# Pad clearing at the start of the first graph-convolution layer, and which engines wait for which part of it

A Trainium2 kernel in raw Bass, reviewed for correctness before it was run.

## The reference

~~~python
import numpy as np
import jax
import jax.numpy as jnp
def _softmax(x, axis=-1):
    return jax.nn.softmax(x, axis=axis)
def _gelu(x):
    return jax.nn.gelu(x, approximate=True)
def _silu(x):
    return jax.nn.silu(x)
def _sigmoid(x):
    return jax.nn.sigmoid(x)
def _layernorm(x, axis=-1, eps=1e-05):
    m = jnp.mean(x, axis=axis, keepdims=True)
    v = jnp.var(x, axis=axis, keepdims=True)
    return (x - m) / jnp.sqrt(v + eps)
def _scatter_add(tgt, idx, src, axis=0):
    return tgt.at[idx].add(src)
def _segment_sum(src, seg, n):
    return jax.ops.segment_sum(src, seg, n)
kernel_name = 'mk_gps_d1_gnn_r8_eb946f'
def setup_inputs(seed: int=0):
    np.random.seed(seed)
    _w = jnp.asarray
    def _rec_inputs():
        import jax
        import jax.numpy as jnp
        _gk = jax.random.key(seed)
        x = -0.0003713 + 1 * jax.random.normal(jax.random.fold_in(_gk, 1), (6250, 256), jnp.float32)
        _s = jax.random.randint(jax.random.fold_in(_gk, 2), (100000,), 0, 6250, jnp.int32)
        _d = jax.random.randint(jax.random.fold_in(_gk, 3), (100000,), 0, 6250, jnp.int32)
        _loop = jnp.arange(6250, dtype=jnp.int32)
        src = jnp.concatenate([_s, _d, _loop])
        dst = jnp.concatenate([_d, _s, _loop])
        _o = jnp.argsort(dst, stable=True)
        src = src[_o]
        dst = dst[_o]
        return (x, src, dst)
    x, src, dst = _rec_inputs()
    def _L0_gnn_setup():
        import jax, jax.numpy as jnp
        import numpy as np
        N_NODES = 6250
        N_EDGES = 200000
        D_IN = 256
        D_HID = 256
        def _gcn_norm(edge_index, num_nodes):
            loops = jnp.arange(num_nodes, dtype=edge_index.dtype)
            src = jnp.concatenate([edge_index[0], loops])
            dst = jnp.concatenate([edge_index[1], loops])
            ones = jnp.ones_like(src, dtype=jnp.float32)
            deg = jax.ops.segment_sum(ones, dst, num_segments=num_nodes)
            dinv = jnp.where(deg > 0, jax.lax.rsqrt(deg), 0.0)
            norm = dinv[src] * dinv[dst]
            return (src, dst, norm)
        def _gcn_layer(x, W, b, src, dst, norm, num_nodes):
            h = x @ W
            msg = h[src] * norm[:, None]
            agg = jax.ops.segment_sum(msg, dst, num_segments=num_nodes)
            return agg + b
        key = jax.random.key(seed)
        k_x, k_e, k_w1, k_w2 = jax.random.split(key, 4)
        glorot = lambda k, fi, fo: jax.random.uniform(k, (fi, fo), jnp.float32, -jnp.sqrt(6.0 / (fi + fo)), jnp.sqrt(6.0 / (fi + fo)))
        return {'x': jax.random.normal(k_x, (N_NODES, D_IN), jnp.float32), 'edge_index': jax.random.randint(k_e, (2, N_EDGES), 0, N_NODES, jnp.int64), 'W1': glorot(k_w1, D_IN, D_HID), 'b1': jnp.zeros((D_HID,), jnp.float32), 'W2': glorot(k_w2, D_HID, D_HID), 'b2': jnp.zeros((D_HID,), jnp.float32)}
    _L0_gnn_all = _L0_gnn_setup()
    _L0_gnn_in = {k: v for k, v in _L0_gnn_all.items() if k in ('W1', 'b1', 'W2', 'b2')}
    del _L0_gnn_all
    def _L0_mix_setup():
        import math
        import jax, jax.numpy as jnp
        import numpy as np
        EPS_DIV = 1e-07
        EPS_NORM = 1e-12
        def _l2_normalize(x, axis):
            n = jnp.sqrt(jnp.sum(x * x, axis=axis, keepdims=True))
            return x / jnp.maximum(n, EPS_NORM)
        key = jax.random.key(seed)
        ks = jax.random.split(key, 5)
        b, N, C = (8, 512, 256)
        x = jax.random.normal(ks[0], (b, N, C), dtype=jnp.float32)
        W_qkv = jax.random.normal(ks[1], (C, 3 * C), dtype=jnp.float32) * (1.0 / math.sqrt(C))
        b_qkv = jax.random.normal(ks[2], (3 * C,), dtype=jnp.float32) * 0.02
        W_out = jax.random.normal(ks[3], (C, C), dtype=jnp.float32) * (1.0 / math.sqrt(C))
        b_out = jax.random.normal(ks[4], (C,), dtype=jnp.float32) * 0.02
        return {'x': x, 'W_qkv': W_qkv, 'b_qkv': b_qkv, 'W_out': W_out, 'b_out': b_out}
    _L0_mix_all = _L0_mix_setup()
    _L0_mix_in = {k: v for k, v in _L0_mix_all.items() if k in ('W_qkv', 'b_qkv', 'W_out', 'b_out')}
    del _L0_mix_all
    def _L0_ffn_setup():
        import jax, jax.numpy as jnp
        import numpy as np
        DIM = 256
        H = 8
        D = 64
        G = 64
        INNER = H * D
        SCALE = D ** (-0.5)
        key = jax.random.key(seed)
        ks = jax.random.split(key, 12)
        B, N = (4, 2048)
        x = jax.random.normal(ks[0], (B, N, DIM), dtype=jnp.float32)
        s = lambda fan_in: 1.0 / np.sqrt(fan_in)
        W_fx = jax.random.normal(ks[1], (DIM, INNER), dtype=jnp.float32) * s(DIM)
        b_fx = jnp.zeros((INNER,), dtype=jnp.float32)
        W_x = jax.random.normal(ks[2], (DIM, INNER), dtype=jnp.float32) * s(DIM)
        b_x = jnp.zeros((INNER,), dtype=jnp.float32)
        A = jax.random.normal(ks[3], (G, D), dtype=jnp.float32)
        Q, _ = jnp.linalg.qr(A.T)
        W_slice = Q[:, :G].astype(jnp.float32)
        b_slice = jnp.zeros((G,), dtype=jnp.float32)
        W_q = jax.random.normal(ks[4], (D, D), dtype=jnp.float32) * s(D)
        W_k = jax.random.normal(ks[5], (D, D), dtype=jnp.float32) * s(D)
        W_v = jax.random.normal(ks[6], (D, D), dtype=jnp.float32) * s(D)
        W_out = jax.random.normal(ks[7], (INNER, DIM), dtype=jnp.float32) * s(INNER)
        b_out = jnp.zeros((DIM,), dtype=jnp.float32)
        temperature = jnp.ones((1, H, 1, 1), dtype=jnp.float32) * 0.5
        return {'x': x, 'W_fx': W_fx, 'b_fx': b_fx, 'W_x': W_x, 'b_x': b_x, 'W_slice': W_slice, 'b_slice': b_slice, 'W_q': W_q, 'W_k': W_k, 'W_v': W_v, 'W_out': W_out, 'b_out': b_out, 'temperature': temperature}
    _L0_ffn_all = _L0_ffn_setup()
    _L0_ffn_in = {k: v for k, v in _L0_ffn_all.items() if k in ('W_fx', 'b_fx', 'W_x', 'b_x', 'W_slice', 'b_slice', 'W_q', 'W_k', 'W_v', 'W_out', 'b_out', 'temperature')}
    del _L0_ffn_all
    return {'x': x, 'src': src, 'dst': dst, 'L0_gnn_W1': _L0_gnn_in['W1'], 'L0_gnn_b1': _L0_gnn_in['b1'], 'L0_gnn_W2': _L0_gnn_in['W2'], 'L0_gnn_b2': _L0_gnn_in['b2'], 'L0_mix_W_qkv': _L0_mix_in['W_qkv'], 'L0_mix_b_qkv': _L0_mix_in['b_qkv'], 'L0_mix_W_out': _L0_mix_in['W_out'], 'L0_mix_b_out': _L0_mix_in['b_out'], 'L0_ffn_W_fx': _L0_ffn_in['W_fx'], 'L0_ffn_b_fx': _L0_ffn_in['b_fx'], 'L0_ffn_W_x': _L0_ffn_in['W_x'], 'L0_ffn_b_x': _L0_ffn_in['b_x'], 'L0_ffn_W_slice': _L0_ffn_in['W_slice'], 'L0_ffn_b_slice': _L0_ffn_in['b_slice'], 'L0_ffn_W_q': _L0_ffn_in['W_q'], 'L0_ffn_W_k': _L0_ffn_in['W_k'], 'L0_ffn_W_v': _L0_ffn_in['W_v'], 'L0_ffn_W_out': _L0_ffn_in['W_out'], 'L0_ffn_b_out': _L0_ffn_in['b_out'], 'L0_ffn_temperature': _L0_ffn_in['temperature']}
def reference(x, src, dst, L0_gnn_W1, L0_gnn_b1, L0_gnn_W2, L0_gnn_b2, L0_mix_W_qkv, L0_mix_b_qkv, L0_mix_W_out, L0_mix_b_out, L0_ffn_W_fx, L0_ffn_b_fx, L0_ffn_W_x, L0_ffn_b_x, L0_ffn_W_slice, L0_ffn_b_slice, L0_ffn_W_q, L0_ffn_W_k, L0_ffn_W_v, L0_ffn_W_out, L0_ffn_b_out, L0_ffn_temperature):
    import jax
    import jax.numpy as jnp
    def _L0_gnn_ref(x, edge_index, W1, b1, W2, b2):
        import jax, jax.numpy as jnp
        import numpy as np
        N_NODES = 6250
        N_EDGES = 200000
        D_IN = 256
        D_HID = 256
        def _gcn_norm(edge_index, num_nodes):
            loops = jnp.arange(num_nodes, dtype=edge_index.dtype)
            src = jnp.concatenate([edge_index[0], loops])
            dst = jnp.concatenate([edge_index[1], loops])
            ones = jnp.ones_like(src, dtype=jnp.float32)
            deg = jax.ops.segment_sum(ones, dst, num_segments=num_nodes)
            dinv = jnp.where(deg > 0, jax.lax.rsqrt(deg), 0.0)
            norm = dinv[src] * dinv[dst]
            return (src, dst, norm)
        def _gcn_layer(x, W, b, src, dst, norm, num_nodes):
            h = x @ W
            msg = h[src] * norm[:, None]
            agg = jax.ops.segment_sum(msg, dst, num_segments=num_nodes)
            return agg + b
        num_nodes = x.shape[0]
        src, dst, norm = _gcn_norm(edge_index, num_nodes)
        z = jax.nn.relu(_gcn_layer(x, W1, b1, src, dst, norm, num_nodes))
        z = jax.nn.relu(_gcn_layer(z, W2, b2, src, dst, norm, num_nodes))
        return z
    def _L0_mix_ref(x, W_qkv, b_qkv, W_out, b_out):
        import math
        import jax, jax.numpy as jnp
        import numpy as np
        EPS_DIV = 1e-07
        EPS_NORM = 1e-12
        def _l2_normalize(x, axis):
            n = jnp.sqrt(jnp.sum(x * x, axis=axis, keepdims=True))
            return x / jnp.maximum(n, EPS_NORM)
        b, N, C = x.shape
        qkv = x @ W_qkv + b_qkv
        q, k, v = jnp.split(qkv, 3, axis=2)
        q = q - jnp.mean(q, axis=2, keepdims=True)
        k = k - jnp.mean(k, axis=2, keepdims=True)
        q2 = q * q
        k2 = k * k
        q2s = jnp.sum(q2, axis=2, keepdims=True)
        k2s = jnp.sum(k2, axis=2, keepdims=True)
        k2 = _l2_normalize(k2 / (k2s + EPS_DIV), axis=-2)
        q2 = _l2_normalize(q2 / (q2s + EPS_DIV), axis=-1)
        kv = jnp.einsum('bnc,bnd->bcd', k2, v)
        t2 = jnp.einsum('bnc,bcd->bnd', q2, kv) / math.sqrt(N)
        attn = v + t2
        return attn @ W_out + b_out
    def _L0_ffn_ref(x, W_fx, b_fx, W_x, b_x, W_slice, b_slice, W_q, W_k, W_v, W_out, b_out, temperature):
        import jax, jax.numpy as jnp
        import numpy as np
        DIM = 256
        H = 8
        D = 64
        G = 64
        INNER = H * D
        SCALE = D ** (-0.5)
        B, N, _ = x.shape
        fx_mid = (x @ W_fx + b_fx).reshape(B, N, H, D).transpose(0, 2, 1, 3)
        x_mid = (x @ W_x + b_x).reshape(B, N, H, D).transpose(0, 2, 1, 3)
        temp = jnp.clip(temperature, 0.1, 5.0)
        slice_weights = jax.nn.softmax((x_mid @ W_slice + b_slice) / temp, axis=-1)
        slice_norm = slice_weights.sum(axis=2)
        slice_token = jnp.einsum('bhnc,bhng->bhgc', fx_mid, slice_weights)
        slice_token = slice_token / (slice_norm[..., None] + 1e-05)
        q = slice_token @ W_q
        k = slice_token @ W_k
        v = slice_token @ W_v
        attn = jax.nn.softmax(jnp.einsum('bhgc,bhkc->bhgk', q, k) * SCALE, axis=-1)
        out_slice = jnp.einsum('bhgk,bhkc->bhgc', attn, v)
        out_x = jnp.einsum('bhgc,bhng->bhnc', out_slice, slice_weights)
        out_x = out_x.transpose(0, 2, 1, 3).reshape(B, N, INNER)
        return out_x @ W_out + b_out
    edge_index = jnp.stack([src, dst])
    xn = _layernorm(x, axis=-1)
    x = x + _L0_gnn_ref(xn, edge_index, L0_gnn_W1, L0_gnn_b1, L0_gnn_W2, L0_gnn_b2) + _L0_mix_ref(xn[None], L0_mix_W_qkv, L0_mix_b_qkv, L0_mix_W_out, L0_mix_b_out)[0]
    x = x + _L0_ffn_ref(_layernorm(x, axis=-1)[None], L0_ffn_W_fx, L0_ffn_b_fx, L0_ffn_W_x, L0_ffn_b_x, L0_ffn_W_slice, L0_ffn_b_slice, L0_ffn_W_q, L0_ffn_W_k, L0_ffn_W_v, L0_ffn_W_out, L0_ffn_b_out, L0_ffn_temperature)[0]
    return x
_drawn_inputs = setup_inputs
def setup_inputs(seed=0):
    import zlib
    import numpy as np
    out = dict(_drawn_inputs(seed))
    spreads = {'L0_gnn_b1': (0.0, 0.1),
     'L0_gnn_b2': (0.0, 0.1),
     'L0_ffn_b_fx': (0.0, 0.1),
     'L0_ffn_b_x': (0.0, 0.8),
     'L0_ffn_b_slice': (0.0, 2.0),
     'L0_ffn_b_out': (0.0, 0.1),
     'L0_ffn_temperature': (0.5, 0.6)}
    factors = {'L0_gnn_W1': 4.216,
     'L0_mix_b_out': 3.481,
     'L0_ffn_W_x': 8.0,
     'L0_ffn_W_slice': 8.0,
     'L0_ffn_W_q': 8.0,
     'L0_ffn_W_k': 8.0}
    for name, (base, spread) in spreads.items():
        noise = np.random.default_rng([zlib.crc32(name.encode()), seed]).standard_normal(out[name].shape)
        drawn = base * np.exp(spread * noise) if base else spread * noise
        out[name] = jnp.asarray(drawn.astype(out[name].dtype))
    for name, factor in factors.items():
        out[name] = (out[name] * factor).astype(out[name].dtype)
    return out
~~~

## The kernel before

This version failed with a data race:

~~~text
RaceCondition: Serialization hazard (Pool instruction with Q7 core 6 writing SBUF partitions 96-111 then Pool instruction with Q7 core 0 writing SBUF partitions 96-111): the earlier instruction is Pool instruction #99 and engine Pool is only synchronized with Pool instructions through #94 when the current instruction issues; two Q7 cores both reading, or both writing, the same 16 SBUF partitions at the same time can corrupt data and hang the Pool engine (seen on trn2 hardware). Make the Pool engine wait for the earlier instruction's completion before it issues the current one.
Earlier instruction:
I-3113 :  PL Memset out=[dt.float16@at_set+6525:[[12800, 128], [128, 50], [1, 3]]] mode=Const constant=0  update:S[pads_ready]++1
Current instruction:
I-3114 :  PL Memset out=[dt.float32@big_set+2457600:[[25600, 32], [1, 12800]]] mode=Const constant=0  update:S[pads_ready]++1
~~~

Parts that the change does not touch are left out, as marked.

~~~python
from contextlib import ExitStack
import concourse.bass as bass
from concourse import mybir
ALU = mybir.AluOpType
ACT = mybir.ActivationFunctionType
F32 = mybir.dt.float32
F16 = mybir.dt.float16
BF16 = mybir.dt.bfloat16
I32 = mybir.dt.int32
AX = mybir.AxisListType
RMAX = bass.bass_isa.ReduceOp.max
P = 128
def divisor(n):
    return max(d for d in range(1, P + 1) if n % d == 0)
def reached(t, least):
    return not isinstance(t, int) or t >= least
def within(t, end):
    return not isinstance(t, int) or t < end
def pipeline(engine, body, tiles, unroll, lead=0, lag=0):
    for t in range(-lead, 2 * unroll):
        body(t, t % unroll, t // unroll)
    rounds = (tiles - 1) // unroll
# ... lines 23 to 28 left out
def gps_layer(nc, x, src, dst, W1, b1, W2, b2, W_qkv, b_qkv, W_mo, b_mo,
              W_fx, b_fx, W_x, b_x, W_sl, b_sl, W_q, W_k, W_v, W_fo, b_fo, temp, out):
    N, C = x.shape
    E = src.shape[0]
    NT = 125
    T = N // NT
    WIN = 5
    WPT = NT // WIN
    NW = T * WPT
    CHUNKS = 2
    CAP = CHUNKS * P
    GW = 125
    G = NW // GW
    KC = T * WIN
    ROWL = divisor(E)
    ROWS = E // ROWL
    HP = divisor(ROWS)
    HC = ROWS // HP
    HEADS, D = 8, W_sl.shape[0]
    HG = HEADS * D
    CB = C // P
    HB = HG // P
    SH = 2048.0
    assert C == 256 and CB == 2 and D == 64 and HG == 512 and G * GW == NW and T * NT == N and T % 2 == 0
    assert 2 * KC <= 512 and E > CAP
    deg_dram = nc.dram_tensor("deg_scratch", (N,), F32, kind="Internal").ap()
    at_dram = nc.dram_tensor("at_scratch", (T, P, T * P), F16, kind="Internal").ap()
    base_dram = nc.dram_tensor("base_scratch", (N, C), F32, kind="Internal").ap()
    xT_dram = nc.dram_tensor("xT_scratch", (T, P, 2 * CB * NT), F32, kind="Internal").ap()
    wT_dram = nc.dram_tensor("wT_scratch", (T, P, HB * NT), F32, kind="Internal").ap()
    x1_dram = nc.dram_tensor("x1_scratch", (N, C), F32, kind="Internal").ap()
    h_dram = nc.dram_tensor("h_scratch", (N, C), F32, kind="Internal").ap()
    with ExitStack() as life:
        def sb(name, shape, dt=F32):
            return life.enter_context(nc.sbuf_tensor(name, shape, dt))
        def sem(name):
            return life.enter_context(nc.semaphore(name))
# ... lines 66 to 102 left out
        ps = life.enter_context(nc.psum_tensor("ps", [P, 8, 512], F32))
# ... lines 104 to 110 left out
        EXPONENT = 0x7F800000
# ... lines 112 to 120 left out
        AT_USED = 2 * CB * C + 2 * C + CB * C + 2 * C + CB * C + C + P // 2
# ... lines 122 to 126 left out
        with ExitStack() as stage:
# ... lines 128 to 179 left out
            NWL = 15
# ... lines 181 to 483 left out
        with ExitStack() as stage:
            RING = 4
# ... lines 486 to 770 left out
        NB = 4
# ... lines 772 to 829 left out
        BATCH = 10
        assert T % BATCH == 0
        BATCHES = T // BATCH
        e_nodes, e_stored, e_src, e_dst_ids = sem("e_nodes"), sem("e_stored"), sem("e_src"), sem("e_dst_ids")
        e_wide, e_scale = sem("e_wide"), sem("e_scale")
        e_turn, e_gathered, e_dst, e_hot, e_multiplied, e_added = (
            sem("e_turn"), sem("e_gathered"), sem("e_dst"), sem("e_hot"), sem("e_multiplied"), sem("e_added"))
        def sum_edges(layer, halves, scratch, un):
            acc = big[:, T:2 * T, :]
            with ExitStack() as stage:
                block = stage.enter_context(nc.Block())
                @block.vector
                def _(dve):
                    nc.vector.tensor_tensor(acc[0:NT], halves[0:NT, :, 0:C], halves[0:NT, :, C:2 * C], ALU.add)
                    nc.vector.memset(key_lo[:, :, :], 0.0).then_inc(e_wide, 1)
                @block.scalar
                def _(act):
                    act.wait_ge(e_wide, layer + 1)
                @block.gpsimd
                def _(pool):
                    pool.wait_ge(e_wide, layer + 1)
                @block.tensor
                def _(pe):
                    pe.wait_ge(e_wide, layer + 1)
                @block.sync
                def _(sp):
                    sp.wait_ge(e_wide, layer + 1)
            with ExitStack() as stage:
                take = carve(scratch)
                src_ids = take([ROWL, 1], I32)
                dst_ids = take([ROWL, 1], I32)
                dst_f = take([ROWL, 1])
                msg = take([ROWL, C])
                turn = take([ROWL, 1])
                hot = take([ROWL, BATCH * NT])
                nodes = take([ROWL, N])
                rows_before, steps_before = layer * ROWS, layer * ROWS * BATCHES
                block = stage.enter_context(nc.Block())
                @block.sync
                def _(sp):
                    sp.dma_start(h_dram.rearrange("(t p) c -> p t c", p=NT), acc[0:NT]).then_inc(e_stored, 16)
                    def load(r):
                        if reached(r, 1):
                            sp.wait_ge(e_multiplied, r * BATCHES + steps_before)
                        for to, of, s in ((src_ids, src, e_src), (dst_ids, dst, e_dst_ids)):
                            sp.dma_start(to, of.rearrange("(r l o) -> r l o", l=ROWL, o=1)[bass.ds(r, 1)]
                                         .rearrange("r l o -> (r l) o")).then_inc(s, 16)
                    load(0)
                    with sp.Fori(1, ROWS) as r:
                        load(r)
                @block.scalar
                def _(act):
                    with act.Fori(0, ROWS) as r:
                        act.wait_ge(e_dst_ids, 16 * r + 16 + 16 * rows_before)
                        nc.scalar.copy(dst_f, dst_ids).then_inc(e_dst, 1)
                @block.gpsimd
                def _(pool):
                    nc.gpsimd.iota(nodes, [[1, N]], base=0, channel_multiplier=0,
                                   allow_small_or_imprecise_dtypes=True).then_inc(e_nodes, 1)
                    pool.wait_ge(e_stored, 16 * layer + 16)
                    nc.gpsimd.memset(turn, 0.0).then_inc(e_turn, 1)
                    with pool.Fori(0, ROWS) as r:
                        pool.wait_ge(e_turn, r + 1 + rows_before + layer)
                        pool.wait_ge(e_src, 16 * r + 16 + 16 * rows_before)
                        nc.gpsimd.tensor_tensor(turn, turn, turn, ALU.add).then_inc(e_turn, 1)
                        pool.indirect_dma_start(
                            out=msg, out_offset=None, in_=h_dram,
                            in_offset=bass.IndirectOffsetOnAxis(ap=src_ids[:, 0:1], axis=0)).then_inc(e_gathered, 16)
                @block.vector
                def _(dve):
                    v = nc.vector
                    dve.wait_ge(e_nodes, layer + 1)
                    dve.wait_ge(e_stored, 16 * layer + 16)
                    v.memset(small[:, 0:1], 0.0).then_inc(e_added, 1)
                    with dve.Fori(0, ROWS) as r:
                        with dve.Fori(0, BATCHES) as m:
                            dve.wait_ge(e_dst, r + 1 + rows_before)
                            n = r * BATCHES + m + steps_before
                            dve.wait_ge(e_added, n + 1 + layer)
                            v.tensor_scalar(hot, nodes[:, bass.ds(m * (BATCH * NT), BATCH * NT)], dst_f, None,
                                            ALU.is_equal).then_inc(e_hot, 1)
                            dve.wait_ge(e_multiplied, n + 1)
                            rows = acc[0:NT, bass.ds(m * BATCH, BATCH), :].rearrange("p t c -> p (t c)")
                            v.tensor_tensor(rows, rows, ps[0:NT, 0:BATCH // 2, :].rearrange("p b c -> p (b c)"),
                                            ALU.add).then_inc(e_added, 1)
                @block.tensor
                def _(pe):
                    with pe.Fori(0, ROWS) as r:
                        with pe.Fori(0, BATCHES) as m:
                            pe.wait_ge(e_gathered, 16 * r + 16 + 16 * rows_before)
                            pe.wait_ge(e_hot, r * BATCHES + m + 1 + steps_before)
                            for h in range(BATCH):
                                mm = nc.tensor.matmul(ps[0:NT, h // 2, (h % 2) * C:(h % 2 + 1) * C],
                                                      lhsT=hot[:, h * NT:(h + 1) * NT], rhs=msg, start=True, stop=True)
                            mm.then_inc(e_multiplied, 1)
            with ExitStack() as stage:
                block = stage.enter_context(nc.Block())
                s0 = layer * 6
                @block.gpsimd
                def _(pool):
                    pool.wait_ge(e_scale, s0 + 1)
                    nc.gpsimd.partition_all_reduce(small[:, 3:4], small[:, 2:3], P, RMAX).then_inc(e_scale, 1)
                @block.scalar
                def _(act):
                    act.wait_ge(e_scale, s0 + 5)
                    nc.scalar.activation(halves[0:NT, :, 0:C], acc[0:NT], ACT.Identity,
                                         scale=small[0:NT, 7:8]).then_inc(e_scale, 1)
                @block.vector
                def _(dve):
                    v = nc.vector
                    v.tensor_reduce(small[0:NT, 2:3], acc[0:NT].rearrange("p t c -> p (t c)"), AX.X, ALU.max,
                                    apply_absolute_value=True).then_inc(e_scale, 1)
                    dve.wait_ge(e_scale, s0 + 2)
                    v.tensor_scalar(small[:, 4:5], small[:, 3:4], 1e-30, None, ALU.max).then_inc(e_scale, 1)
                    dve.wait_ge(e_scale, s0 + 3)
                    v.tensor_scalar(small[:, 5:6].bitcast(I32), small[:, 4:5].bitcast(I32), EXPONENT, None, ALU.bitwise_and)
                    v.tensor_scalar(small[:, 6:7].bitcast(I32), small[:, 4:5].bitcast(I32), EXPONENT, EXPONENT,
                                    ALU.bitwise_and, ALU.bitwise_xor).then_inc(e_scale, 1)
                    dve.wait_ge(e_scale, s0 + 4)
                    v.tensor_scalar(small[:, 7:8], small[:, 6:7], 2.0 ** 13, None, ALU.mult)
                    v.tensor_scalar(small[:, 8:9], small[:, 5:6], 2.0 ** -14, None, ALU.mult).then_inc(e_scale, 1)
                    dve.wait_ge(e_scale, s0 + 5)
                    v.tensor_scalar(un[:, :], un[:, :], small[:, 8:9], None, ALU.mult)
                    dve.wait_ge(e_scale, s0 + 6)
                    v.scalar_tensor_tensor(out=halves[0:NT, :, C:2 * C], in0=acc[0:NT], scalar=small[0:NT, 7:8],
                                           in1=halves[0:NT, :, 0:C], op0=ALU.mult, op1=ALU.subtract)
        with nc.If(general == 1):
            sum_edges(0, hs, big_f[:, 0:T * C], dun)
        RING = 5
        ACT_LO = (4, 9, 14, 19, 24)
        UNITS = -(-WPT // 2)
        with ExitStack() as stage:
            take = carve(big_f[:, T * C:])
            hot_hi = take([P, RING, CHUNKS, KC], F16)
            hot_lo = take([P, RING, CHUNKS, P], F16)
            iota_hi = take([P, KC], F16)
            iota_lo = take([P, P], F16)
            apart = take([P, CHUNKS, P], F16)
            agg = take([P, 2, C])
            low = take([P, 2, C])
            aggT = take([P, 2, CB, NT])
            zb = take([P, 2, C])
            zs = take([P, 2, C])
            low_made = sem("low_made")
            apart_ready, act_lo_ready = sem("apart_ready"), sem("act_lo_ready")
            iotas_ready, pads_ready = sem("l1_iotas_ready"), sem("pads_ready")
            hot_ready, built, at_stored = sem("hot_ready"), sem("built"), sem("at_stored")
            at_out = [sem("at_out0"), sem("at_out1")]
            summed, low_ready, agg_ready = sem("summed"), sem("low_ready"), sem("agg_ready")
            agg_turned, aggT_ready, multiplied = sem("agg_turned"), sem("aggT_ready"), sem("multiplied")
            zb_ready, z_ready = sem("zb_ready"), sem("z_ready")
            block = stage.enter_context(nc.Block())
            @block.gpsimd
            def _(pool):
                g = nc.gpsimd
                g.iota(iota_hi, [[1, KC]], base=0, channel_multiplier=0, allow_small_or_imprecise_dtypes=True)
                g.iota(iota_lo, [[1, P]], base=1, channel_multiplier=0,
                       allow_small_or_imprecise_dtypes=True).then_inc(iotas_ready, 1)
                for b in range(2):
                    g.memset(at[:, b, :].rearrange("p (k d) -> p k d", d=P)[:, :, NT:P], 0.0).then_inc(pads_ready, 1)
                g.memset(big_f[96:P, 0:T * C], 0.0).then_inc(pads_ready, 1)
                pool.wait_ge(pads_ready, 3)
                def tile(t, b, u):
                    pool.wait_ge(z_ready, t + 1)
                    g.tensor_tensor(hs2[0:NT, bass.ds(t, 1), C:2 * C].rearrange("p t c -> p (t c)"), zs[0:NT, b, :],
                                    hs2[0:NT, bass.ds(t, 1), 0:C].rearrange("p t c -> p (t c)"),
                                    ALU.subtract).then_inc(low_made, 1)
                pipeline(pool, tile, T, 2)
            @block.vector
            def _(dve):
                v = nc.vector
                dve.wait_ge(iotas_ready, 1)
                def hots(t, i):
                    w, s = t * WPT + i, i % RING
                    if reached(w, RING):
                        dve.wait_ge(built, w - RING + 1)
                    for c in range(CHUNKS):
                        last = v.tensor_scalar(hot_hi[:, s, c, :], iota_hi, key_hi[:, bass.ds(w, 1), c], None,
                                               ALU.is_equal)
                        if i not in ACT_LO:
                            last = v.tensor_scalar(hot_lo[:, s, c, :], iota_lo, key_lo[:, bass.ds(w, 1), c], None,
                                                   ALU.is_equal)
                    last.then_inc(hot_ready, 1)
                def gather(t, b):
                    dve.wait_ge(low_ready, t + 1)
                    if reached(t, 2):
                        dve.wait_ge(agg_turned, t - 1)
                    v.tensor_tensor(agg[0:NT, b, :], ps[0:NT, 2 + b, 0:C], low[0:NT, b, :], ALU.add).then_inc(agg_ready, 1)
                def bias(t, b):
                    dve.wait_ge(multiplied, t + 1)
                    if reached(t, 2):
                        dve.wait_ge(z_ready, t - 1)
                    v.scalar_tensor_tensor(out=zb[0:NT, b, :], in0=ps[0:NT, 5, b * C:(b + 1) * C],
                                           scalar=dun[0:NT, bass.ds(t, 1)], in1=b1b[0:NT, :],
                                           op0=ALU.mult, op1=ALU.add).then_inc(zb_ready, 1)
                def tile(t, b, u):
                    for i in range(WPT):
                        if within(t, T - 1):
                            hots(t + 1, i)
                        if i == 7 and reached(t, 1):
                            gather(t - 1, 1 - b)
                        if i == 17 and reached(t, 1):
                            bias(t - 1, 1 - b)
                pipeline(dve, tile, T, 2, lead=1, lag=1)
            @block.tensor
            def _(pe):
                te = nc.tensor
                def build(t, i, b):
                    w, s, unit = t * WPT + i, i % RING, t * UNITS + i // 2
                    pe.wait_ge(hot_ready, w + 1)
                    if i in ACT_LO:
                        pe.wait_ge(act_lo_ready, t * len(ACT_LO) + ACT_LO.index(i) + 1)
                    if i % 2 == 0 and reached(unit, 2):
                        pe.wait_ge(at_stored, unit - 1)
                    for c in range(CHUNKS):
                        mm = te.matmul(ps[:, (b * UNITS + i // 2) % 2, i % 2 * KC:(i % 2 + 1) * KC],
                                       lhsT=hot_lo[:, s, c, :], rhs=hot_hi[:, s, c, :],
                                       start=(c == 0), stop=(c == CHUNKS - 1))
                    mm.then_inc(built, 1)
                def self_loops(t, b):
                    if reached(t, 2):
                        pe.wait_ge(agg_ready, t - 1)
                    te.matmul(ps[:, 2 + b, :], lhsT=ident16[:, :], rhs=hs[:, bass.ds(t, 1), :].rearrange("p t c -> p (t c)"),
                              start=True, stop=False)
                def aggregate(t, b, ks):
                    for k in ks:
                        if k == 0:
                            pe.wait_ge(at_stored, (t + 1) * UNITS)
                        mm = te.matmul(ps[:, 2 + b, :], lhsT=at[:, b, k * P:(k + 1) * P], rhs=hs[:, k, :],
                                       start=False, stop=(k == T - 1))
                        if k == T - 1:
                            mm.then_inc(summed, 1)
                def turn(t, b):
                    pe.wait_ge(agg_ready, t + 1)
                    for c in range(CB):
                        mm = te.transpose(ps[:, 4, (b * CB + c) * NT:(b * CB + c + 1) * NT],
                                          agg[0:NT, b, c * P:(c + 1) * P], ident[0:NT, 0:NT])
                    mm.then_inc(agg_turned, 1)
                def multiply(t, b):
                    pe.wait_ge(aggT_ready, t + 1)
                    for c in range(CB):
                        mm = te.matmul(ps[0:NT, 5, b * C:(b + 1) * C], lhsT=aggT[:, b, c, :], rhs=w1[:, c, :],
                                       start=(c == 0), stop=(c == CB - 1))
                    mm.then_inc(multiplied, 1)
                def tile(t, b, u):
                    for i in range(WPT):
                        if within(t, T - 1):
                            build(t + 1, i, 1 - b)
                        if reached(t, 0) and within(t, T) and i == 1:
                            self_loops(t, b)
                        if reached(t, 0) and within(t, T) and i >= 2:
                            aggregate(t, b, range((i - 2) * T // (WPT - 2), (i - 1) * T // (WPT - 2)))
                        if i == 8 and reached(t, 1):
                            turn(t - 1, 1 - b)
                        if i == 11 and reached(t, 1):
                            multiply(t - 1, 1 - b)
                pe.wait_ge(pads_ready, 3)
                pipeline(pe, tile, T, 2, lead=1, lag=1)
            @block.scalar
            def _(act):
                a = nc.scalar
                act.wait_ge(iotas_ready, 1)
                act.wait_ge(pads_ready, 3)
                LO_BEFORE = [max(0, i // 2 - 2) for i in ACT_LO]
                def store(t, m, b, u):
                    here = min(2, WPT - 2 * m)
                    act.wait_ge(built, t * WPT + 2 * m + here)
                    if m == 0 and reached(t, 2):
                        act.wait_ge(summed, t - 1)
                        act.wait_ge(at_out[b], 16 * u)
                    bank = (b * UNITS + m) % 2
                    to = at[:, b, :].rearrange("p (k d) -> p k d", d=P)[:, :, 2 * m * WIN:(2 * m + here) * WIN]
                    a.copy(to.rearrange("p k (i j) -> p i k j", j=WIN),
                           ps[:, bank, 0:here * KC].rearrange("p (i k j) -> p i k j", i=here, j=WIN)
                           ).then_inc(at_stored, 1)
                def low_hots(t, n):
                    i = ACT_LO[n]
                    w, s, k = t * WPT + i, i % RING, t * len(ACT_LO) + n
                    if reached(w, RING):
                        act.wait_ge(built, w - RING + 1)
                    if reached(k, 1):
                        act.wait_ge(act_lo_ready, k)
                    for c in range(CHUNKS):
                        a.activation(apart[:, c, :], iota_lo, ACT.Square, scale=-1.0,
                                     bias=key_lo[:, bass.ds(w, 1), c]).then_inc(apart_ready, 1)
                    act.wait_ge(apart_ready, CHUNKS * (k + 1))
                    for c in range(CHUNKS):
                        last = a.activation(hot_lo[:, s, c, :], apart[:, c, :], ACT.Relu, scale=-1.0, bias=ones[:, 0:1])
                    last.then_inc(act_lo_ready, 1)
                def lows(t, b):
                    act.wait_ge(summed, t + 1)
                    if reached(t, 2):
                        act.wait_ge(agg_ready, t - 1)
                    a.copy(low[0:NT, b, :], ps[0:NT, 2 + b, C:2 * C]).then_inc(low_ready, 1)
                def keep(t, b):
                    act.wait_ge(agg_turned, t + 1)
                    if reached(t, 2):
                        act.wait_ge(multiplied, t - 1)
                    a.copy(aggT[:, b].rearrange("p a b -> p (a b)"), ps[:, 4, b * CB * NT:(b + 1) * CB * NT]).then_inc(aggT_ready, 1)
                def relu(t, b):
                    act.wait_ge(zb_ready, t + 1)
                    if reached(t, 2):
                        act.wait_ge(low_made, t - 1)
                    for to in (zs[0:NT, b, :], hs2[0:NT, bass.ds(t, 1), 0:C].rearrange("p t c -> p (t c)")):
                        last = a.activation(to, zb[0:NT, b, :], ACT.Relu, scale=dsc[0:NT, bass.ds(t, 1)])
                    last.then_inc(z_ready, 1)
                def tile(t, b, u):
                    for m in range(UNITS):
                        if within(t, T - 1):
                            if m in LO_BEFORE:
                                low_hots(t + 1, LO_BEFORE.index(m))
                            store(t + 1, m, *shifted_slot(b, u, 1, 2))
                        if m == 0 and reached(t, 1):
                            lows(t - 1, 1 - b)
                        if m == 4 and reached(t, 1):
                            keep(t - 1, 1 - b)
                        if m == 10 and reached(t, 1):
                            relu(t - 1, 1 - b)
                pipeline(act, tile, T, 2, lead=1, lag=1)
            @block.sync
            def _(sp):
                def tile(t, b, u):
                    sp.wait_ge(at_stored, (t + 1) * UNITS)
                    sp.wait_ge(pads_ready, 3)
                    sp.dma_start(at_dram[bass.ds(t, 1)].rearrange("t p n -> (t p) n"), at[:, b, :]).then_inc(at_out[b], 16)
                pipeline(sp, tile, T, 2)
                sp.wait_ge(at_out[0], 16 * (T // 2))
                sp.wait_ge(at_out[1], 16 * (T // 2))
        with nc.If(general == 1):
            sum_edges(1, hs2, hs_f32, dun2)
        take = carve(key_lo[:, :, :].rearrange("p w c -> p (w c)"))
        s_sum = take([P, HB, C])
        w_sum = take([P, HB])
        w_acc = take([P, HB, NT])
        take = carve(key_hi[:, :, :].rearrange("p w c -> p (w c)"))
        w2 = take([P, CB, C])
        b2b = take([P, C])
        take = carve(hs_f32)
        pmat = take([P, HB, C])
        bfb = take([P, C])
        final_rest = hs_f32[:, HB * C + C:]
        take = carve(final_rest)
        wfx = take([P, CB, HG])
        wfo = take([P, HB, C])
        bfx = take([P, HG])
        bdq = take([P, P])
        bdk = take([P, P])
        bdv = take([P, P])
        sT = take([P, CB, HB, P])
        tok = take([P, HB, P])
        tokT = take([P, HB, P])
        qT = take([P, HB, P])
        kT = take([P, HB, P])
        vv = take([P, HB, P])
        sc = take([P, HB, D])
        at_w = take([P, HB, P])
        atT = take([P, HB, P])
        oT = take([P, HB, P])
        smax = take([P, HB])
        ssum = take([P, HB])
        wrec = take([P, HB])
        tmp = take([P, D])
        zeroed, loaded = sem("f_zeroed"), sem("f_loaded")
        WS = 2.0 ** 15
        with ExitStack() as stage:
            take = carve(big_f[:, T * C:])
            agg = take([P, 2, C])
            low = take([P, 2, C])
            aggT = take([P, 2, CB, NT])
            zb = take([P, 2, C])
            base_in = take([P, 2, C])
            x1 = take([P, 2, C])
            xn2 = take([P, 2, C])
            xn2h = take([P, 2, C], F16)
            xn2l = take([P, 2, C], F16)
            xn2T = take([P, 2, 2, CB * NT], F16)
            lg = take([P, 2, HEADS, D])
            ew = take([P, 2, HEADS, D])
            ewh = take([P, 2, HG], F16)
            ewl = take([P, 2, HG], F16)
            wt = take([P, 2, HB, NT])
            hmax = take([P, 2, HEADS])
            hsum = take([P, 2, HEADS])
            st = take([P, 2, 6])
            mv = take([P, 2, 2])
            rstd = take([P, 2])
            w2_loaded = sem("w2_loaded")
            at_loaded, base_loaded = [sem(f"l2_at_loaded{b}") for b in range(2)], [sem(f"l2_base_loaded{b}") for b in range(2)]
            x1_out, w_out = [sem(f"x1_out{b}") for b in range(2)], [sem(f"w_out{b}") for b in range(2)]
            summed, low_ready, agg_ready = sem("l2_summed"), sem("l2_low_ready"), sem("l2_agg_ready")
            agg_turned, aggT_ready, multiplied = sem("l2_agg_turned"), sem("l2_aggT_ready"), sem("l2_multiplied")
            x1_ready, ln_step, xn2_ready = sem("x1_ready"), sem("l2_ln_step"), sem("xn2_ready")
            xn2_turned, xn2T_ready, logits_ready = sem("xn2_turned"), sem("xn2T_ready"), sem("logits_ready")
            shifted, exp_ready, soft_step, w_ready = sem("shifted"), sem("exp_ready"), sem("soft_step"), sem("w_ready")
            w_turned, wt_ready, w_added, s_added = sem("w_turned"), sem("wt_ready"), sem("w_added"), sem("s_added")
            zb_ready, std_ready, xn2_step = sem("l2_zb_ready"), sem("l2_std_ready"), sem("xn2_step")
            acc_ready = sem("acc_ready")
            block = stage.enter_context(nc.Block())
            @block.sync
            def _(sp):
                sp.dma_start(w2, W2.rearrange("(b p) n -> p b n", p=P)).then_inc(w2_loaded, 16)
                sp.dma_start(b2b, b2.rearrange("(a n) -> a n", a=1).to_broadcast([P, C])).then_inc(w2_loaded, 16)
                def tile(t, b, u):
                    if reached(t, 2):
                        sp.wait_ge(summed, t - 1)
                    sp.dma_start(at[:, b, :], at_dram[bass.ds(t, 1)].rearrange("t p n -> (t p) n")).then_inc(at_loaded[b], 16)
                    if reached(t, 2):
                        sp.wait_ge(x1_ready, t - 1)
                    sp.dma_start(base_in[0:NT, b, :], base_dram[bass.ds(t * NT, NT), :]).then_inc(base_loaded[b], 16)
                pipeline(sp, tile, T, 2)
            @block.tensor
            def _(pe):
                te = nc.tensor
                def sum_tile(t, b, u, k):
                    if k == 0:
                        pe.wait_ge(at_loaded[b], 16 * u + 16)
                        if reached(t, 2):
                            pe.wait_ge(agg_ready, t - 1)
                    te.matmul(ps[:, b, :], lhsT=at[:, b, k * P:(k + 1) * P], rhs=hs2[:, k, :],
                              start=(k == 0), stop=False)
                    if k == T - 1:
                        te.matmul(ps[:, b, :], lhsT=ident16[:, :],
                                  rhs=hs2[:, bass.ds(t, 1), :].rearrange("p t c -> p (t c)"),
                                  start=False, stop=True).then_inc(summed, 1)
                def turn(t, b):
                    pe.wait_ge(agg_ready, t + 1)
                    for c in range(CB):
                        mm = te.transpose(ps[:, 2, c * NT:(c + 1) * NT], agg[0:NT, b, c * P:(c + 1) * P], ident[0:NT, 0:NT])
                    mm.then_inc(agg_turned, 1)
                def multiply(t, b):
                    pe.wait_ge(aggT_ready, t + 1)
                    for c in range(CB):
                        mm = te.matmul(ps[0:NT, 3, 0:C], lhsT=aggT[:, b, c, :], rhs=w2[:, c, :],
                                       start=(c == 0), stop=(c == CB - 1))
                    mm.then_inc(multiplied, 1)
                def turn_x(t, b):
                    pe.wait_ge(xn2_ready, t + 1)
                    for h, x_half in enumerate((xn2h, xn2l)):
                        for c in range(CB):
                            n = h * CB + c
                            mm = te.matmul(ps[:, 3, n * NT:(n + 1) * NT], lhsT=x_half[0:NT, b, c * P:(c + 1) * P],
                                           rhs=ident16[0:NT, 0:NT], start=True, stop=True)
                    mm.then_inc(xn2_turned, 1)
                def logits(t, b):
                    pe.wait_ge(xn2T_ready, t + 1)
                    for c in range(CB):
                        for xh, wh in ((0, 0), (0, 1), (1, 0)):
                            mm = te.matmul(ps[0:NT, 4, :], lhsT=xn2T[:, b, xh, c * NT:(c + 1) * NT], rhs=wlog16[:, wh, c, :],
                                           start=(c == 0 and xh == wh == 0), stop=(c == CB - 1 and xh == 1))
                    mm.then_inc(logits_ready, 1)
                def weigh(t, b):
                    pe.wait_ge(w_ready, t + 1)
                    if reached(t, 1):
                        pe.wait_ge(wt_ready, t)
                    for p in range(HB):
                        for w_half in (ewh, ewl):
                            mm = te.matmul(ps[:, 5, p * NT:(p + 1) * NT], lhsT=w_half[0:NT, b, p * P:(p + 1) * P],
                                           rhs=ident16[0:NT, 0:NT], start=(w_half is ewh), stop=(w_half is ewl))
                    mm.then_inc(w_turned, 1)
                    for p in range(HB):
                        for w_half, x_half in ((ewh, xn2h), (ewh, xn2l), (ewl, xn2h)):
                            mm = te.matmul(ps[:, 6 + p // 2, (p % 2) * C:(p % 2 + 1) * C],
                                           lhsT=w_half[0:NT, b, p * P:(p + 1) * P], rhs=x_half[0:NT, b, :],
                                           start=False, stop=False, skip_group_check=True)
                    mm.then_inc(s_added, 1)
                def tile(t, b, u):
                    for k in range(T):
                        if reached(t, 0) and within(t, T):
                            sum_tile(t, b, u, k)
                        if reached(t, 1) and within(t, T + 1):
                            for at_k, do in ((6, turn), (12, multiply), (28, turn_x), (34, logits)):
                                if k == at_k:
                                    do(t - 1, 1 - b)
                        if k == 42 and reached(t, 2):
                            weigh(t - 2, b)
                for h in range(2):
                    te.matmul(ps[:, 6 + h, :], lhsT=zeros[:, :], rhs=w1[:, :, :], start=True, stop=False,
                              skip_group_check=True)
                pe.wait_ge(w2_loaded, 32)
# ... lines 1309 to 1543 left out
_INS = ['x', 'src', 'dst', 'L0_gnn_W1', 'L0_gnn_b1', 'L0_gnn_W2', 'L0_gnn_b2', 'L0_mix_W_qkv', 'L0_mix_b_qkv',
# ... lines 1545 to 1547 left out
def kernel(**inputs):
# ... lines 1549 to 1554 left out
    for name in _INS:
        a = _np.ascontiguousarray(inputs[name])
        arrays[f"in_{name}_dram"] = a
        args.append(nc.dram_tensor(f"in_{name}_dram", a.shape, _mybir.dt.from_np(a.dtype), kind="ExternalInput").ap())
    out = nc.dram_tensor("out_0_dram", inputs["x"].shape, _mybir.dt.float32, kind="ExternalOutput").ap()
# ... lines 1560 to 1563 left out
~~~

## The change

GpSimd clears two kinds of padding at the start of this layer: the three unused columns of every 128-column block in both `at` buffers, and partitions 96 to 127 of the region that will hold `hs2`. The change makes GpSimd finish the `at` pads before it starts the `big_f` clear, because the two clears put different Q7 cores on the same partitions. It also narrows the other waits. TensorE and the store DMA wait only for the `at` pads, and ScalarE waits for the `big_f` clear only just before its first write to `hs2`, so that the long clear overlaps the first tile.

~~~diff
--- before.py
+++ after.py
@@ -986,8 +986,9 @@
                 g.iota(iota_lo, [[1, P]], base=1, channel_multiplier=0,
                        allow_small_or_imprecise_dtypes=True).then_inc(iotas_ready, 1)
                 for b in range(2):
                     g.memset(at[:, b, :].rearrange("p (k d) -> p k d", d=P)[:, :, NT:P], 0.0).then_inc(pads_ready, 1)
+                pool.wait_ge(pads_ready, 2)
                 g.memset(big_f[96:P, 0:T * C], 0.0).then_inc(pads_ready, 1)
                 pool.wait_ge(pads_ready, 3)
                 def tile(t, b, u):
                     pool.wait_ge(z_ready, t + 1)
@@ -1082,15 +1083,14 @@
                         if i == 8 and reached(t, 1):
                             turn(t - 1, 1 - b)
                         if i == 11 and reached(t, 1):
                             multiply(t - 1, 1 - b)
-                pe.wait_ge(pads_ready, 3)
+                pe.wait_ge(pads_ready, 2)
                 pipeline(pe, tile, T, 2, lead=1, lag=1)
             @block.scalar
             def _(act):
                 a = nc.scalar
                 act.wait_ge(iotas_ready, 1)
-                act.wait_ge(pads_ready, 3)
                 LO_BEFORE = [max(0, i // 2 - 2) for i in ACT_LO]
                 def store(t, m, b, u):
                     here = min(2, WPT - 2 * m)
                     act.wait_ge(built, t * WPT + 2 * m + here)
@@ -1127,8 +1127,10 @@
                         act.wait_ge(multiplied, t - 1)
                     a.copy(aggT[:, b].rearrange("p a b -> p (a b)"), ps[:, 4, b * CB * NT:(b + 1) * CB * NT]).then_inc(aggT_ready, 1)
                 def relu(t, b):
                     act.wait_ge(zb_ready, t + 1)
+                    if not reached(t, 1):
+                        act.wait_ge(pads_ready, 3)
                     if reached(t, 2):
                         act.wait_ge(low_made, t - 1)
                     for to in (zs[0:NT, b, :], hs2[0:NT, bass.ds(t, 1), 0:C].rearrange("p t c -> p (t c)")):
                         last = a.activation(to, zb[0:NT, b, :], ACT.Relu, scale=dsc[0:NT, bass.ds(t, 1)])
@@ -1149,9 +1151,9 @@
             @block.sync
             def _(sp):
                 def tile(t, b, u):
                     sp.wait_ge(at_stored, (t + 1) * UNITS)
-                    sp.wait_ge(pads_ready, 3)
+                    sp.wait_ge(pads_ready, 2)
                     sp.dma_start(at_dram[bass.ds(t, 1)].rearrange("t p n -> (t p) n"), at[:, b, :]).then_inc(at_out[b], 16)
                 pipeline(sp, tile, T, 2)
                 sp.wait_ge(at_out[0], 16 * (T // 2))
                 sp.wait_ge(at_out[1], 16 * (T // 2))
~~~

## The check

The check is the build for the chip, then a run in the instruction-level simulator with its race detector on. The run must end, and the outputs must be finite and agree with the reference within bounds. The ways it can end:

A. it passes
B. a data race: two accesses to the same memory (SBUF, PSUM or DRAM) that nothing orders, a PSUM bank conflict among them
C. a semaphore race: a wait that different increments can meet, or an increment or clear that is not ordered with a wait and can change what the wait sees
D. deadlock or hang: instructions wait on each other for ever, whether the build finds the cycle, the simulator stops, or the run times out
E. NaN or inf turns up in an output or on the way
F. wrong values: finite, but they differ from the reference by more than the check allows
G. a read of memory that was never written or still holds another tile's data, or an access out of bounds
H. the build refuses the kernel: no space, an operand or instruction that the hardware rules do not allow, or a check of the builder such as low-precision accumulation
I. the chip stops the program with an error

## The review, before the run

**Reported hazard.** The old run stopped because a memset of `at` (core 6 on partitions 96-111) could overlap the `big_f[96:P, ...]` memset (core 0 on the same partitions). `pool.wait_ge(pads_ready, 2)` now stands between them.

The only increments before that wait are the two from the `at` loop, so a count of 2 means both are complete. The iotas come earlier in the same queue. Each core works through its share in order, so completion of the second `at` memset covers them. The GpSimd skill page asks for exactly this, a wait on the producer's semaphore. The wait for 3 still separates the `big_f` clear from the `tensor_tensor` stream, which runs on partitions 0-124 with one fixed core mapping.

**Semaphore counts.** `pads_ready` gets 1, 1, then 1 more after GpSimd has itself seen 2. A wait for 2 can only mean the two `at` pads, and a wait for 3 can only mean all three. Nothing clears it, and no increment sits in a loop on the device.

**`at` pads (columns 125-127 of each block).**
- GpSimd writes them; TensorE reads them in `aggregate` as part of `at[:, b, k * P:(k + 1) * P]`, after `pe.wait_ge(pads_ready, 2)`.
- The sync DMA reads all of `at[:, b, :]` after its own wait for 2.
- ScalarE lost its wait, but `store` writes only columns below 125. It also waits on `built`, which TensorE raises after its wait for 2, so even a coarse overlap test sees an order.

**`hs2` (partitions 96-127 of `big_f[:, 0:T * C]`).** The clear covers 12800 fp32 per partition, which is T·2C fp16 with T = 50 and C = 256. It overlaps live rows 96-124, so every write of `hs2` must follow it.
- In this block the writers are `relu` on ScalarE and `tile` on GpSimd.
- GpSimd waits for 3 before its pipeline.
- `relu` waits under `if not reached(t, 1)`. Its first call comes from `tile(1, ...)` with `t - 1 = 0`, a Python integer, so `reached(0, 1)` is false and the wait is emitted. All later `relu` calls follow it in ScalarE order. A symbolic `t` skips the wait, but only after the unrolled prologue.

This is the place that deserves the least trust, since a wrong guard would let the clear erase fresh rows; the trace closes it.

**What now runs beside the long clear.** Carved buffers (`hot_hi`, `hot_lo`, `apart`, `agg`, `low`, `aggT`, `zb`, `zs`) start at `big_f[:, T * C:]`, outside it. `at` is in another tensor, and the general path uses `hs_f32` as separate scratch while `hs2` is live. If `hs`, `w1`, `key_lo` or `ones` lay under the clear, the old order would have destroyed them too.

**Layer 2.** TensorE reads `hs2[:, k, :]` with pad rows 125-127 and no longer waits for 3 itself. The `Block` exit has to order this. The low halves written by GpSimd already rely on the same boundary, because layer 2 shows no `low_made` wait.

**Deadlock.** The new GpSimd wait depends on its own earlier memsets. The `relu` wait depends only on GpSimd, which needs nothing from ScalarE before the third memset. Every other change loosens a wait.

**PSUM and ring reuse, checked with the earlier start.**
- Banks 0/1: `build` waits for `at_stored >= unit - 1`.
- Banks 2/3: `self_loops` waits for `agg_ready`, and `gather` follows `low_ready`.
- Bank 4: `multiply(t-1)` waits for `keep(t-1)` before `turn(t)` is issued.
- Bank 5: `multiply(t)` depends on `gather(t)`, which follows `bias(t-1)` on VectorE.
- Slot 4 of `hot_lo`, filled by ScalarE, waits for `built >= w - 4`.

None of these used the old wait for 3.

**Numerics.** No arithmetic changes, and the same bytes are zeroed before the same readers.

The remaining doubt is code after the old stopping point that is left out here.

A 0.84, B 0.06, C 0.02, D 0.02, E 0.01, F 0.03, G 0.01, H 0.005, I 0.005.

Forecast: A

## The result

The version passed the check.

## Why

**The two clears on GpSimd.** The earlier run settles this place. The message names `I-3113` as the earlier instruction; its offset 6525 is 6400 + 125, so it is the `at` memset for `b = 1`. Against it stood `I-3114`, whose offset 2457600 is 96 × 25600, the start of `big_f[96:P, ...]`. In that version nothing stood between the two.

Now `pool.wait_ge(pads_ready, 2)` does, and this version passes. The only increments before that wait are the two from the `at` loop, so a count of 2 means that both memsets have completed. A wait for 1 would have left the second memset open, which is the pair the tool named (not run).

**The narrowed waits.** A count of 2 is unambiguous for the other engines. GpSimd issues the third memset only after it has seen 2, so the third increment cannot stand in for an `at` pad. TensorE reads whole blocks, `at[:, b, k * P:(k + 1) * P]`, after its wait for 2. The sync engine stores all of `at[:, b, :]` after its own. Lowering TensorE's wait to 1 would have left the clear of the second buffer unordered with TensorE's first reads of it (not run). The sync engine's wait repeats an order that it also gets through `at_stored` and `built`, as long as TensorE waits for 2.

**ScalarE without its early wait.** `store` writes columns `2 * m * WIN` to `(2 * m + here) * WIN`. With `WPT = 25` the last trip has `m = 12` and `here = 1`, and ends at column 125, where the pad begins. It also waits on `built`, which TensorE raises only after its wait for 2.

**The long clear against `hs2`.** The clear covers partitions 96 to 127, while `relu` writes partitions 0 to 124, so rows 96 to 124 are shared. The wait for 3 sits under `if not reached(t, 1)`.

The prologue runs t = -1, 0, 1, 2, 3 with Python integers. `relu(t - 1, 1 - b)` is first called at t = 1, so its argument is 0, `reached(0, 1)` is false, and the wait is emitted. Every later `relu` follows in ScalarE order. Had the guard been `if reached(t, 1)`, `relu(0)` would have been unordered with the clear, and fresh rows could have been zeroed (not run). GpSimd's own writes to `hs2` follow `pool.wait_ge(pads_ready, 3)`.

**Reads of the `hs2` padding.** In this block TensorE multiplies by `hs`, so dropping to 2 costs it nothing here. The `hs2` rows 125 to 127 are read in layer 2, behind the end of this block.

**No cycle.** In code order, the third memset and its increment come before GpSimd's first wait on `z_ready`. ScalarE's wait for 3 therefore rests on instructions that need nothing from ScalarE.

**Not settled.** The definitions of `hs2`, `big_f` and `at`, and the loop part of `pipeline`, are left out. That `hs2` lies in `big_f[:, 0:T * C]` is read from the sizes (12800 fp32 equal T·2C fp16) and from how the scratch regions are used. Whether the `general` path ran is not shown, nor is any time saved.

## On a chip

The pass says nothing about time on a chip, and no measurement is shown that the long clear really overlaps the first tile. The tool message says that two Q7 cores writing the same 16 partitions at the same time can corrupt data and hang the Pool engine on trn2 hardware; by the code, completion waits now stand before and after the `big_f` memset, which starts at partition 96, whichever core serves which partitions.

## The review in hindsight

The forecast was right. Two steps decided it. One was the count on `pads_ready`, where the review saw that the third increment comes only after GpSimd has itself seen 2, so a wait for 2 keeps one meaning. The other was the trace of the guard in `relu`: it found the first call at `tile(1, ...)` with argument 0, where the wait is emitted, instead of trusting that a condition on `t` would hold for the right trip.

One citation is loose. The review says the GpSimd page "asks for exactly this", but that page describes an instruction that reads partitions which another core wrote just before. Here both instructions write. The closer source was the printed tool message, which names two writes and asks for the wait. The conclusion does not change.

The review rightly left some doubt on code that is left out above.

## What to carry to other kernels

Two GpSimd instructions that start at different partitions can put different Q7 cores on the same 16 partitions, and the race detector counts even two writes to different bytes as a hazard; put a completion wait between them. When one semaphore counts several clears and a reader's wait is lowered, check which increments can make up the lower count. When a wait moves into a guarded call, trace the guard with the value of the first real call and confirm that the wait is emitted before the first write it protects.
